# A change to a kernel

A Trainium2 kernel in raw Bass. Each change is traced through the code before it is run; then its result is given, and at the end why.

## The inputs

From the reference program:

~~~python
kernel_name = 'mk_adj_preln_d4_adj_r2_f03cf6'
~~~

The reference program's inputs, by name, type and shape:

~~~text
x: float32 [4096, 128]
adj: float32 [4096, 4096]
L0_gnn_W: float32 [128, 128]
L0_gnn_b: float32 [128]
L1_gnn_W: float32 [128, 128]
L1_gnn_b: float32 [128]
L2_gnn_weight: float32 [128, 128]
L2_gnn_a_l: float32 [128]
L2_gnn_a_r: float32 [128]
L2_gnn_b: float32 [128]
L3_gnn_gat_W: float32 [3, 128, 128]
L3_gnn_gat_a: float32 [3, 256, 1]
L3_gnn_edge_Wih: float32 [384, 128]
L3_gnn_edge_Whh: float32 [384, 128]
L3_gnn_edge_bih: float32 [384]
L3_gnn_edge_bhh: float32 [384]
L3_gnn_node_Wih: float32 [384, 128]
L3_gnn_node_Whh: float32 [384, 128]
L3_gnn_node_bih: float32 [384]
L3_gnn_node_bhh: float32 [384]
~~~

## The kernel

This version passes the check below. Parts that the changes do not touch are left out, as marked.

~~~python
import itertools
import math
from contextlib import ExitStack
import concourse.bass as bass
from concourse import mybir
from concourse.alu_op_type import AluOpType as ALU
ACT = mybir.ActivationFunctionType
AX = mybir.AxisListType
F32 = mybir.dt.float32
F32R = mybir.dt.float32r
BF16 = mybir.dt.bfloat16
I32 = mybir.dt.int32
FP8 = mybir.dt.float8e4
P = 128
N = 4096
T = N // P
W = 512
C = N // W
Q = W // P
G = T // Q
UNIT = Q * W
HEADS = 3
EPS = 1e-5
# ... lines 24 to 34 left out
SCORES = 2 * HEADS
# ... lines 36 to 41 stand in the diff
AHEAD = 2
EARLY = T - 2 * Q
PLACES = 3
MARGIN = 20.0
# ... lines 46 to 53 stand in the diff
NORM_STEPS, NORM_SUMS, NORM_EXP = 19, 3, 16
PREP_HEAD, PREP_PARTS, PREP_STEPS, PREP_ACT = 9, 2, 10, 8
SLOW_STEPS = 1
CELL_A, CELL_STEPS = 3, 6
def at(c, step, off, size):
    if isinstance(c, int):
        return slice(step * c + off, step * c + off + size)
    return bass.ds(c * step + off, size)
class Steps:
    def __init__(self, eng, sem, k, c):
        self.eng, self.sem, self.k, self.base, self.n = eng, sem, k, c * k, 0
    def inc(self, instruction):
        self.n += 1
        instruction.then_inc(self.sem, 1)
    def link(self, instruction):
        self.inc(instruction)
# ... lines 70 to 79 stand in the diff
            return ctx.enter_context(nc.sbuf_tensor(name, shape, dt))
        def sem(name):
            return ctx.enter_context(nc.semaphore(name))
# ... lines 83 to 85 left out
        bank = [ctx.enter_context(nc.psum_tensor(f"bank{i}", [P, W], F32)) for i in range(8)]
        a_lo = shared("a_lo", [P, G * UNIT], F32R)
        ring = sb("ring", [P, G * UNIT])
        x = sb("x", [P, N])
        s_hi = shared("s_hi", [P, N], F32R)
        reg1 = sb("reg1", [P, N])
        s_lo = shared("s_lo", [P, N], F32R)
        reg2 = sb("reg2", [P, N])
        h_hi = shared("h_hi", [P, N], F32R)
        reg3 = sb("reg3", [P, N + T])
        h_lo = shared("h_lo", [P, N], F32R)
        reg4 = sb("reg4", [P, N + W])
        a_hi = shared("a_hi", [P, 8192], F32R)
        work = sb("work", [P, 8192])
        outT = sb("outT", [P, W])
        hn = sb("hn", [P, W])
        hT = sb("hT", [P, W])
        wts = sb("wts", [P, 10 * P])
        gru = sb("gru", [P, 4 * 3 * P])
        cols = sb("cols", [P, 21])
        diag = sb("diag", [P, T])
        ident = sb("ident", [P, P])
        ident_r = sb("ident_r", [P, P], F32R)
        ones = sb("ones", [P, P])
# ... lines 110 to 114 left out
        b2all = sb("b2all", [P, P])
        wel = sb("wel", [P, P])
        wlr = sb("wlr", [P, 2])
        wa = sb("wa", [P, SCORES])
        gb = sb("gb", [P, 8])
        dinv0 = sb("dinv0", [P, T])
        dinv1 = sb("dinv1", [P, T])
# ... lines 122 to 124 left out
        bnst = sb("bnst", [P, C * 6])
        bnmv = sb("bnmv", [P, 6])
        elr = sb("elr", [P, 2 * T])
# ... lines 128 to 143 left out
        w0t, w1t, w2, w2t = (wts[:, i * P:(i + 1) * P] for i in range(4))
# ... lines 145 to 149 left out
        rows = reg4[0:1, 0:2 * P]
        degp = reg4[:, 512:512 + 2 * T]
        deg = reg4[:, 1024:1024 + 7 * T]
# ... lines 153 to 158 stand in the diff
        def gat_acc(c, i):
            b = (0, 5)[c % 2] + i // 2
            return bank[b][:, (i % 2) * 256:(i % 2) * 256 + P + 1]
        SP = 7680
# ... lines 163 to 165 left out
        def plus_minus(region, b):
            both = region[:, b * (UNIT // 2):(b + 1) * (UNIT // 2)]
# ... lines 168 to 173 left out
        SPLIT = (Q - WHOLE) * W
        def edge_hi(n):
            first = (MASKS - 1) * UNIT // 2 + (n % HIGHS) * SPLIT
# ... lines 177 to 181 left out
        VT = T * HEADS * WINDOWS
# ... lines 183 to 194 left out
        THREE = HEADS * W
# ... lines 196 to 213 left out
        LAST = HEADS - 1
# ... lines 215 to 219 left out
        def tile_high(n):
            first = THREE + cut_index(n) % PLACES * W
            return s_lo[:, first:first + W]
# ... lines 223 to 231 stand in the diff
        NODE = ("deg", "agg0", "agg1", "gat")
        s_ln, s_root, s_hturn, s_hT, s_proj, s_pkeep = (
            {p: sem(f"{p}_{what}") for p in NODE}
            for what in ("norm_steps", "norm_root", "h_turned", "hT_kept", "projected", "projection_kept"))
        s_pkeep_act = sem("agg1_projection_kept_act")
        s_scale = {p: sem(f"{p}_scale_steps") for p in ("agg0", "agg1")}
# ... lines 238 to 247 stand in the diff
        s_gmax, s_grelu, s_gexp, s_gy = sem("gat_max"), sem("gat_relu"), sem("gat_exp"), sem("gat_weights")
        s_gmm = s_mm["gat"]
        s_hkept = sem("gat_h_kept")
        s_fix = {p: sem(f"{p}_diagonal_cleared") for p in ("edge", "out")}
# ... lines 252 to 270 left out
        s_src, s_gm, s_ga, s_gv, s_ct, s_res = ({p: sem(f"{p}_{what}") for p in ("edge", "out")}
                                                for what in ("cell_source", "gates_multiplied", "gates_tanh",
                                                             "gates_steps", "cell_turned", "result"))
# ... lines 274 to 281 stand in the diff
                arrival[p, n] = landed[n % SLOTS[p]]
        def mask_load(n):
            if n < MLOADS:
# ... lines 285 to 290 stand in the diff
        def ring_at(p, g, off=0, size=UNIT, c=0):
            slot = (c * G + g) % SLOTS[p]
# ... lines 293 to 298 left out
        PARTS = ("edge", "out")
        def guards_loaded(c):
            return s_guards[c % 2], 16 * (c // 2 + 1)
# ... lines 302 to 326 stand in the diff
            def store_masks(n):
                sp.wait_ge(s_made, n + 1)
                sp.dma_start(masks_d[n * P:(n + 1) * P, :], made[n % MASKS][2]).then_inc(s_stored[n % MASKS], 16)
            def load_masks(n):
                b, _ = mask_load(n)
                if n < MASKS:
                    sp.wait_ge(s_mm["edge"], C * G)
                elif n < MLOADS + MASKS:
                    sp.wait_ge(s_mm["norm"], n - MASKS + 1)
                elif n < 2 * MLOADS:
                    sp.wait_ge(s_ct["edge"], C)
# ... lines 338 to 344 stand in the diff
                load("edge", n)
# ... lines 346 to 355 left out
            def spread(first_row, c, dst):
                return sp.dma_start(dst.rearrange("p (k i) -> p k i", k=HEADS),
                                    lines_d[first_row:first_row + HEADS, c * W:(c + 1) * W].unsqueeze(0)
                                    .to_broadcast([P, HEADS, W]))
# ... lines 360 to 401 left out
        def _(pool):
# ... lines 403 to 416 left out
        def _(act):
            def root(p, c):
                act.wait_ge(s_ln[p], c * LN_STEPS[p] + LN_ROOT[p])
                if p == "gat":
                    act.activation(rstd[:, Q:2 * Q], rstd[:, 0:Q], ACT.Ln).then_inc(s_log, 1)
                    act.wait_ge(s_log, c + 1)
# ... lines 423 to 458 stand in the diff
                tiles_ = slice(first, end)
# ... lines 460 to 476 stand in the diff
                    for g in range(G):
                        if c > 1 and g == 1:
                            finish_hT(p, c - 1)
                        if c > 1 and g == 4:
                            project_keep(p, c - 2)
                        if c > 0 and g == 3:
# ... lines 483 to 508 stand in the diff
                act.activation(reg2[:, at(c, W, -W, W)], bank[3][:, :], ACT.Copy).then_inc(s_hT["gat"], 1)
            def keep_h(c):
                act.wait_ge(s_ln["gat"], c * LN_STEPS["gat"])
                act.activation(reg1[:, at(c, W, -W, W)], hn[:, :], ACT.Relu).then_inc(s_hkept, 1)
# ... lines 513 to 711 left out
        def _(dve):
            def spread(ap, n, axis=2):
# ... lines 714 to 720 stand in the diff
                dve.memset(wconst[:, WINDOWS + b:WINDOWS + b + 1], float(WINDOWS - b))
            dve.wait_ge(s_pc, 3)
            dve.tensor_scalar(offdiag[:, :], ident[:, :], -1.0, 1.0, ALU.mult, ALU.add)
# ... lines 724 to 747 stand in the diff
                for q in range(Q):
                    last = dve.bn_stats(stats[:, q * 6:(q + 1) * 6], x[:, at(c, W, q * P, P)])
                s.link(last)
                hold(dve)
                for q in range(Q):
# ... lines 753 to 806 stand in the diff
                s.done()
            def bn_norm(g):
                if g:
                    dve.wait_ge(s_bnturn, g)
# ... lines 811 to 817 stand in the diff
                    last = dve.scalar_tensor_tensor(xq, bank[2][:, q * P:(q + 1) * P], dinv[:, at(c, Q, q - Q, 1)],
                                                    xq, ALU.mult, ALU.add)
# ... lines 820 to 852 stand in the diff
                            agg_project(p, c - 1)
                        if c > 0 and g == 6:
                            dve.wait_ge(s_hturn[p], c - 1)
                            s.inc(norm_out(s, p, c - 1, c))
                            s.done()
                        dve.wait_ge(s_ahi[p], n + 1)
# ... lines 859 to 872 stand in the diff
# ... lines 873 to 875 left out
            def gat_nodes_in(c, s):
                e = el02[:, at(c, Q, -Q, Q)]
                dve.wait_ge(s_mm["gat"], c * G)
# ... lines 879 to 886 left out
                for q in range(Q):
                    xq = x[:, at(c, W, q * P - W, P)]
# ... lines 889 to 902 left out
                s = Steps(dve, s_pkeep["gat"], U_STEPS, c - 1)
# ... lines 904 to 938 left out
                s = Steps(dve, s_ln["gat"], LN_STEPS["gat"], c - 1)
# ... lines 940 to 942 left out
                        sa = Steps(dve, s_ln["agg1"], LN_STEPS["agg1"], C - 1)
# ... lines 944 to 1048 left out
            s = Steps(dve, s_ln["gat"], LN_STEPS["gat"], C - 1)
# ... lines 1050 to 1056 left out
                    s = Steps(dve, s_gv["edge"], CELL_STEPS, c - 2)
# ... lines 1058 to 1074 left out
            s = Steps(dve, s_gv["edge"], CELL_STEPS, C - 2)
# ... lines 1076 to 1134 left out
            s = Steps(dve, s_gv["edge"], CELL_STEPS, C - 1)
# ... lines 1136 to 1261 left out
        def _(pe):
            def turn(dst, src, m=P):
# ... lines 1264 to 1272 stand in the diff
                                 start=True, stop=True)
# ... lines 1274 to 1282 stand in the diff
                    pe.wait_ge(s_hkept, c)
                    src = reg1[:, at(c, W, -W, W)]
# ... lines 1285 to 1302 stand in the diff
                    pe.wait_ge(s_pkeep_act, c - 1)
                    pe.matmul(bank[5][:, :], wel[:, :], hT[:, :], start=True, stop=True)
                    for q in range(Q):
                        pe.matmul(bank[6][:, 2 * q:2 * q + 2], hT[:, q * P:(q + 1) * P], wlr[:, :],
                                  start=True, stop=True)
                    for q in range(Q):
                        last = pe.matmul(bank[4][:, q * P:(q + 1) * P], hT[:, q * P:(q + 1) * P], w2,
                                         start=True, stop=True)
                else:
                    pe.wait_ge(s_pkeep_act, C)
                    pe.wait_ge(s_pkeep[p], (c - 1) * U_STEPS)
                    for q in range(Q):
# ... lines 1315 to 1329 stand in the diff
                    if c > 1:
                        pe.wait_ge(s_ne, (c - 2) * NORM_STEPS + NORM_SUMS)
                else:
                    pe.wait_ge(s_ln[p], (c - 1) * LN_STEPS[p])
                hold(pe)
                turn(bank[0 if p == "norm" and c == C else 2], outT, m).then_inc(s_turn[p], 1)
            def own_rows(acc, c):
                for q in range(Q):
                    t = c * Q + q
# ... lines 1339 to 1351 stand in the diff
                    for g in range(G):
# ... lines 1353 to 1364 stand in the diff
                        if c == 0 and g == 7 or c > 0 and g == 2:
# ... lines 1366 to 1375 left out
                        last.then_inc(s_mm[p], 1)
# ... lines 1377 to 1380 left out
                        if c > 0 and g == 5:
# ... lines 1382 to 1390 stand in the diff
                elif c == 1:
                    pe.wait_ge(s_pkeep_act, C)
                    pe.wait_ge(s_pkeep["agg1"], C)
                else:
                    pe.wait_ge(s_sum["agg1"], C)
                for g in range(G):
# ... lines 1397 to 1413 left out
                    if c > 1 and g == 4:
# ... lines 1415 to 1420 stand in the diff
                if g == 0:
                    if c > 1:
                        pe.wait_ge(s_sum["edge"], c - 1)
                        pe.wait_ge(s_src["edge"], c - 1)
                    elif c == 1:
                        pe.wait_ge(s_hT["gat"], C)
# ... lines 1427 to 1439 left out
                    part, tile = ring_at("edge", g, q * W, W, c=c), slice(t * P, (t + 1) * P)
# ... lines 1441 to 1636 left out
~~~

## The check

Each version is built for the chip and then run in the instruction-level simulator with its race detector on. The run must end, and the outputs must be finite and agree with the reference within bounds. A version can fail by a data race, a semaphore race, a deadlock, NaN or inf, wrong values, a read of memory that it has not written, or a refusal by the build. The simulator fills memory that was never written with NaN and refuses most reads of bytes that still belong to an earlier tile.

## Change 1, to the kernel above

~~~diff
--- before.py
+++ after.py
@@ -36,6 +36,9 @@
 RING_EDGE = 6
 RING_OUT = 4
 MASKS = 4
+UNIT_SLOTS = 6
+ROW_SLOTS = 5
+HALVES = 2 * T
 MLOADS = 8
 HIGHS = 3
 TILES = 7
@@ -46,8 +49,10 @@
 GBUFS = 3
 WINDOW_MIN = 2.3e-19
 ROUND = 12582912.0
-LN_STEPS = {"deg": 5, "agg0": 6, "agg1": 6, "gat": 10}
-LN_ROOT = {"deg": 3, "agg0": 4, "agg1": 4, "gat": 9}
+DEG_STEPS, DEG_ROOT = 5, 3
+LN_FIRST = 4
+LN_STEPS = {"agg0": 6, "agg1": 6, "gat": 10}
+LN_ROOT = {"agg0": 4, "agg1": 4, "gat": 9}
 GAT_TAKEN = 5
 U_STEPS = 7
 EDGE_STEPS = 4
@@ -70,10 +75,6 @@
         self.eng.wait_ge(self.sem, self.base + self.n)
     def done(self):
         assert self.n == self.k, (self.sem, self.n)
-def over_chunks(eng, body):
-    body(0, True)
-    with eng.Fori(1, C) as c:
-        body(c, False)
 def build(nc, x_d, rows_d, cols_d, diag_d, w_d, gru_d, col_d, row_d, masks_d, lines_d, xs_d, hs_d, out_d):
     with ExitStack() as ctx:
         def sb(name, shape, dt=F32):
@@ -153,6 +154,11 @@
         def gunit(g):
             b = g % GBUFS
             return work[:, b * UNIT:(b + 1) * UNIT]
+        first_stats, first_mv = reg4[:, 2048:2048 + 6 * T], reg4[:, 2304:2304 + 2 * T]
+        first_rstd, b0all = reg4[:, 2432:2432 + 3 * T], reg4[:, 2560:2560 + P]
+        first_hT = [hT[:, :], hn[:, :], outT[:, :]]
+        def layer_hn(c):
+            return (hn, outT)[c % 2]
         xw = reg3[:, :].rearrange("p (t f) -> p t f", f=P + 1)
         def by_dve(n):
             return 2 if n % 2 else 1
@@ -223,9 +229,11 @@
         def cell_state(p, c):
             return reg2[:, at(c, W, -W, W)] if p == "edge" else h_chunk
         s_passed = sem("waits_passed")
-        s_const, s_xin = sem("constants_loaded"), sem("x_loaded")
-        s_rows = [sem(f"row_tile_loaded{i}") for i in range(4)]
+        s_const, s_xin = sem("constants_loaded"), [sem(f"x_half_loaded{i}") for i in range(2)]
+        s_rows = [sem(f"row_half_loaded{i}") for i in range(G)]
+        s_gru = sem("cell_weights_loaded")
         s_unit = [sem(f"unit_loaded{i}") for i in range(G)]
+        s_gb = sem("gate_biases")
         s_pc, s_dc, s_pw, s_dw = sem("pool_constants"), sem("dve_constants"), sem("weights_made"), sem("weights_kept")
         s_degd, s_dega, s_degs = sem("degree_half_dve"), sem("degree_half_act"), sem("degree_steps")
         s_degr = sem("degree_root")
@@ -238,10 +246,10 @@
         s_log = sem("gat_norm_log")
         s_bnstat = sem("bn_statistics")
         s_bn, s_bnroot, s_bnnorm, s_bnturn = sem("bn_steps"), sem("bn_root"), sem("bn_normalised"), sem("bn_turned")
-        s_ahi, s_alo = ({p: sem(f"{p}_unit_{what}") for p in ("agg0", "agg1")} for what in ("high", "low"))
+        s_ahi, s_alo = ({p: sem(f"{p}_unit_{what}") for p in ("agg1",)} for what in ("high", "low"))
         PASSES = ("agg0", "agg1", "gat", "edge", "norm", "out")
         s_mm = {p: sem(f"{p}_unit_multiplied") for p in PASSES}
-        s_sum, s_turn = ({p: sem(f"{p}_{what}") for p in ("agg0", "agg1", "edge", "norm")}
+        s_sum, s_turn = ({p: sem(f"{p}_{what}") for p in ("agg1", "edge", "norm")}
                          for what in ("sum_kept", "sum_turned"))
         s_e02 = sem("gat_exponentials")
         s_xone, s_xscale = sem("gat_ones_column"), sem("gat_projection_scaled")
@@ -274,8 +282,9 @@
         s_store = sem("out_stored")
         def hold(eng):
             eng.sem_inc(s_passed, 1)
-        SLOTS = {"agg0": G, "agg1": G, "gat": G, "edge": RING_EDGE, "out": RING_OUT}
-        arrival, landed = {}, [0] * G
+        SLOTS = {"agg1": G, "gat": G, "edge": RING_EDGE, "out": RING_OUT}
+        arrival = {}
+        landed = [16 * len(range(slot, C * G, UNIT_SLOTS)) if slot < UNIT_SLOTS else 0 for slot in range(G)]
         for p in SLOTS:
             for n in range(C * G):
                 landed[n % SLOTS[p]] += 16
@@ -285,6 +294,21 @@
                 return n % MASKS, 16 * (n // MASKS + 1)
             b = n % MLOADS
             return b, 16 * (n // MLOADS + (2 if b < MASKS else 0))
+        def block_unit(g, c):
+            return g * C + c
+        def row_half(t, half):
+            slot = (2 * t + half) % ROW_SLOTS
+            if slot < G - UNIT_SLOTS:
+                return ring[:, (UNIT_SLOTS + slot) * UNIT:(UNIT_SLOTS + slot + 1) * UNIT]
+            slot -= G - UNIT_SLOTS - 1
+            return work[:, slot * UNIT:(slot + 1) * UNIT]
+        def row_summed(t, half):
+            if t < Q:
+                return s_dega, 2 * t + half + 1
+            return (s_dega, t + Q + 1) if half else (s_degd, t - Q + 1)
+        def block_slot(g, c):
+            n = block_unit(g, c)
+            return n % UNIT_SLOTS, 16 * (n // UNIT_SLOTS + 1)
         def loaded(p, c, g):
             n = c * G + g
             return s_unit[n % SLOTS[p]], arrival[p, n]
@@ -302,25 +326,40 @@
         block = ctx.enter_context(nc.Block())
         @block.sync
         def _(sp):
-            sp.dma_start(x[:, :].rearrange("p (t f) -> p t f", f=P),
-                         x_d.rearrange("(t p) f -> p t f", p=P)).then_inc(s_xin, 16)
-            for dst, src in ((wts, w_d), (cols, col_d), (rows, row_d), (gru, gru_d), (diag, diag_d)):
+            for i, half in enumerate((slice(0, T // 2), slice(T // 2, T))):
+                sp.dma_start(x[:, :].rearrange("p (t f) -> p t f", f=P)[:, half, :],
+                             x_d.rearrange("(t p) f -> p t f", p=P)[:, half, :]).then_inc(s_xin[i], 16)
+            for dst, src in ((cols, col_d), (rows, row_d), (wts, w_d), (diag, diag_d)):
                 sp.dma_start(dst[:, :], src).then_inc(s_const, 16)
-            for s in range(4):
-                sp.dma_start(ring[:, s * N:(s + 1) * N], rows_d[s * P:(s + 1) * P, :]).then_inc(s_rows[s], 16)
-            with sp.Fori(1, C) as c:
-                for s in range(4):
-                    sp.wait_ge(s_degd, c * 4 + (s - 3))
-                    sp.wait_ge(s_dega, c * 4 + (s - 3))
-                    sp.dma_start(ring[:, s * N:(s + 1) * N], rows_d[at(c, W, s * P, P), :]).then_inc(s_rows[s], 16)
-            user = {}
+            def load_row(r):
+                t, half = r // 2, r % 2
+                if r >= ROW_SLOTS:
+                    sp.wait_ge(*row_summed((r - ROW_SLOTS) // 2, (r - ROW_SLOTS) % 2))
+                sp.dma_start(row_half(t, half),
+                             rows_d[t * P:(t + 1) * P, half * UNIT:(half + 1) * UNIT]).then_inc(s_rows[r % G], 16)
+            def load_unit(u):
+                g, c = u // C, u % C
+                n, slot = c * G + g, u % UNIT_SLOTS
+                if u >= UNIT_SLOTS:
+                    sp.wait_ge(s_mm["agg0"], u - UNIT_SLOTS + 1)
+                sp.dma_start(ring[:, slot * UNIT:(slot + 1) * UNIT],
+                             cols_d[n * P:(n + 1) * P, :]).then_inc(s_unit[slot], 16)
+            for r in range(2 * Q):
+                load_row(r)
+            for u in range(C * G):
+                load_unit(u)
+                if u + 2 * Q < HALVES:
+                    load_row(u + 2 * Q)
+                if u == G:
+                    sp.dma_start(gru[:, :], gru_d).then_inc(s_gru, 16)
+            user = {u % UNIT_SLOTS: ("agg0", u) for u in range(C * G - UNIT_SLOTS, C * G)}
             def load(p, n):
                 slot = n % SLOTS[p]
                 if slot in user:
                     sp.wait_ge(*unit_read(*user[slot]))
                 else:
-                    sp.wait_ge(s_degd, T - 3 + slot // 2)
-                    sp.wait_ge(s_dega, T - 3 + slot // 2)
+                    sp.wait_ge(*row_summed(T - 1, 0))
+                    sp.wait_ge(*row_summed(T - 1, 1))
                 user[slot] = (p, n)
                 sp.dma_start(ring[:, slot * UNIT:(slot + 1) * UNIT],
                              cols_d[n * P:(n + 1) * P, :]).then_inc(s_unit[slot], 16)
@@ -338,7 +377,7 @@
                 else:
                     sp.wait_ge(s_mm["norm"], n - MLOADS + 1)
                 sp.dma_start(kept[b][2], masks_d[n * P:(n + 1) * P, :]).then_inc(s_mload[b], 16)
-            for p in ("agg0", "agg1", "gat"):
+            for p in ("agg1", "gat"):
                 for n in range(C * G):
                     load(p, n)
             for n in range(RING_EDGE):
@@ -423,36 +462,62 @@
                     act.activation(rstd[:, 2 * Q:3 * Q], rstd[:, Q:2 * Q], ACT.Exp, scale=-0.5).then_inc(s_root[p], 1)
                 else:
                     act.activation(rstd[:, Q:2 * Q], rstd[:, 0:Q], ACT.Sqrt).then_inc(s_root[p], 1)
-            def keep_hT(p, c, first, func):
-                act.wait_ge(s_hturn[p], c + 1)
-                if not first:
-                    act.wait_ge(s_proj[p], c)
-                elif p != "deg":
-                    act.wait_ge(s_proj[NODE[NODE.index(p) - 1]], C)
-                act.activation(hT[:, :], bank[3][:, :], func).then_inc(s_hT[p], 1)
-            def deg_body(c, first):
-                for s in range(4):
-                    act.wait_ge(s_rows[s], c * 16 + 16)
-                    if s or not first:
-                        act.wait_ge(s_dega, c * 4 + s)
-                    act.activation(work[:, 0:N // 2], ring[:, s * N + N // 2:(s + 1) * N], ACT.Copy,
-                                   accum_out=degp[:, at(c, 2 * Q, 2 * s + 1, 1)]).then_inc(s_dega, 1)
-                    if s == 0:
-                        root("deg", c)
-                    if s == 2:
-                        keep_hT("deg", c, first, ACT.Relu)
-            over_chunks(act, deg_body)
-            act.wait_ge(s_degs, 3)
-            act.activation(deg[:, 3 * T:5 * T], deg[:, T:3 * T], ACT.Sqrt).then_inc(s_degr, 1)
             def project_keep(p, c):
                 act.wait_ge(s_proj[p], c + 1)
                 if p == "agg0":
-                    act.activation(reg3[:, at(c, W, 0, W)], bank[4][:, :], ACT.Identity,
+                    act.activation(reg3[:, at(c, W, 0, W)], bank[c][:, :], ACT.Identity,
                                    bias=cols[:, 0:1]).then_inc(s_pkeep[p], 1)
                 else:
                     act.activation(xw[:, at(c, Q, 0, Q), 0:P], bank[4][:, :].rearrange("p (q f) -> p q f", q=Q), ACT.Copy)
                     act.activation(reg4[:, at(c, W, 0, W)], bank[5][:, :], ACT.Copy,
                                    scale=1 - SLOPE).then_inc(s_pkeep_act, 1)
+            def row_sum(t, half=1):
+                act.wait_ge(s_rows[2 * (t % Q) + half], 16 * (t // Q + 1))
+                _, count = row_summed(t, half)
+                if count > 1:
+                    act.wait_ge(s_dega, count - 1)
+                act.activation(work[:, 0:UNIT], row_half(t, half), ACT.Copy,
+                               accum_out=degp[:, 2 * t + half:2 * t + half + 1]).then_inc(s_dega, 1)
+            def degree_root(g):
+                act.wait_ge(s_degs, g * DEG_STEPS + DEG_ROOT)
+                d = deg[:, :].rearrange("p (s t) -> p s t", t=T)[:, :, g * Q:(g + 1) * Q]
+                act.activation(d[:, 3:5, :], d[:, 1:3, :], ACT.Sqrt).then_inc(s_degr, 1)
+            def support_hT(c):
+                act.wait_ge(s_hturn["deg"], c + 1)
+                if c >= 3:
+                    act.wait_ge(s_proj["deg"], c - 2)
+                act.activation(first_hT[c % 3], bank[c % 4][:, :], ACT.Relu).then_inc(s_hT["deg"], 1)
+            row_sum(0, 0)
+            row_sum(0, 1)
+            act.wait_ge(s_ln["deg"], 3)
+            act.activation(first_rstd[:, T:2 * T], first_rstd[:, 0:T], ACT.Sqrt).then_inc(s_root["deg"], 1)
+            row_sum(1, 0)
+            for c in range(C):
+                support_hT(c)
+                if c + 3 < 2 * Q:
+                    row_sum((c + 3) // 2, (c + 3) % 2)
+            degree_root(0)
+            for g in range(1, G):
+                for q in range(Q):
+                    row_sum(g * Q + q)
+                degree_root(g)
+            def layer_hT(c):
+                act.wait_ge(s_hturn["agg0"], c + 1)
+                act.wait_ge(s_proj["deg"] if c == 0 else s_proj["agg0"], c if c else C)
+                act.activation(hT[:, :], bank[c][:, :], ACT.Relu).then_inc(s_hT["agg0"], 1)
+            for c in range(C):
+                if c > 2:
+                    project_keep("agg0", c - 3)
+                if c > 1:
+                    layer_hT(c - 2)
+                root("agg0", c)
+            project_keep("agg0", C - 3)
+            layer_hT(C - 2)
+            project_keep("agg0", C - 2)
+            layer_hT(C - 1)
+            project_keep("agg0", C - 1)
+            act.wait_ge(s_bn, 2)
+            act.activation(bnmv[:, 3:4], bnmv[:, 2:3], ACT.Sqrt).then_inc(s_bnroot, 1)
             def exponentials(first, end):
                 act.wait_ge(s_pkeep["agg1"], end // Q)
                 v = elr[:, 2 * first:2 * end].rearrange("p (t h) -> p h t", h=2)
@@ -460,17 +525,17 @@
                 act.activation(el02[:, tiles_], v[:, 0, :], ACT.Exp, scale=SLOPE).then_inc(s_e02, 1)
                 act.activation(ew02[:, tiles_], v[:, 1, :], ACT.Exp, scale=SLOPE).then_inc(s_e02, 1)
                 act.activation(er08[:, tiles_], v[:, 1, :], ACT.Copy, scale=1 - SLOPE).then_inc(s_e02, 1)
-            for p in ("agg0", "agg1"):
+            for p in ("agg1",):
                 def finish_hT(p, c):
                     act.wait_ge(s_hturn[p], c)
-                    act.wait_ge(s_proj["deg" if p == "agg0" else "agg0"], C)
+                    act.wait_ge(s_proj["agg0"], C)
                     act.wait_ge(s_proj[p], c - 1)
                     act.activation(hT[:, :], bank[3][:, :], ACT.Relu).then_inc(s_hT[p], 1)
                 def keep_sum(p, c):
                     act.wait_ge(s_mm[p], c * G)
                     if c > 1:
                         act.wait_ge(s_turn[p], c - 1)
-                    elif p == "agg1":
+                    else:
                         act.wait_ge(s_bnturn, C)
                     act.activation(outT[:, :], bank[(c - 1) % 2][:, :], ACT.Copy).then_inc(s_sum[p], 1)
                 for c in range(C):
@@ -483,26 +548,17 @@
                             keep_sum(p, c)
                         if c > 0 and g == 5:
                             root(p, c - 1)
-                        if p == "agg1" and c == C - 1 and g == 6:
+                        if c == C - 1 and g == 6:
                             exponentials(0, EARLY)
                         act.wait_ge(*loaded(p, c, g))
                         if g >= 4 or c:
                             act.wait_ge(s_mm[p], c * G + (g - 3))
-                        elif p == "agg1":
-                            act.wait_ge(s_mm["agg0"], G * C - 3 + g)
                         elif g == 0:
                             act.wait_ge(s_dega, T)
                         act.activation(a_hi[:, (g % 4) * UNIT:(g % 4 + 1) * UNIT],
                                        ring[:, ring_at(p, g)], ACT.Copy).then_inc(s_ahi[p], 1)
                 finish_hT(p, C - 1)
                 keep_sum(p, C)
-                if p == "agg0":
-                    project_keep(p, C - 2)
-                    root(p, C - 1)
-                    finish_hT(p, C)
-                    project_keep(p, C - 1)
-                    act.wait_ge(s_bn, 2)
-                    act.activation(bnmv[:, 3:4], bnmv[:, 2:3], ACT.Sqrt).then_inc(s_bnroot, 1)
             act.wait_ge(s_pkeep_act, EARLY // Q)
             def store_hT(c):
                 act.wait_ge(s_hturn["gat"], c)
@@ -714,7 +770,7 @@
                 shape = [P, ap.shape[1]]
                 shape.insert(axis, n)
                 return ap.unsqueeze(axis).to_broadcast(shape)
-            s = Steps(dve, s_dc, 2, 0)
+            s = Steps(dve, s_dc, 1, 0)
             dve.memset(inv32[:, :], 1.0 / 32)
             for b in range(WINDOWS):
                 dve.memset(wconst[:, b:b + 1], STEP * b + LIFT)
@@ -724,24 +780,28 @@
             dve.tensor_copy(ident_r[:, :], ident[:, :])
             s.inc(dve.tensor_reduce(select[:, :], ident[:, :].rearrange("p (q m) -> p m q", q=Q)[:, 0:ECOLS, :],
                                     AX.X, ALU.add))
-            dve.wait_ge(s_const, 16 * 5)
-            for cell in range(2):
-                bi, bh = 9 + 6 * cell, 12 + 6 * cell
-                dve.tensor_tensor(gb[:, 4 * cell:4 * cell + 2], cols[:, bi:bi + 2], cols[:, bh:bh + 2], ALU.add)
-                dve.tensor_copy(gb[:, 4 * cell + 2:4 * cell + 3], cols[:, bi + 2:bi + 3])
-                last = dve.tensor_copy(gb[:, 4 * cell + 3:4 * cell + 4], cols[:, bh + 2:bh + 3])
-            s.link(last)
             s.done()
-            gb_v = gb[:, :].rearrange("p (c g) -> p c g", g=4)[:, :, 0:2]
-            s = Steps(dve, s_dw, 2, 0)
-            s.inc(dve.tensor_scalar(gb_v, gb_v, 0.5, None, ALU.mult))
-            dve.wait_ge(s_pw, 1)
-            dve.tensor_copy(wlr[:, :], bank[7][:, 0:2])
-            dve.tensor_copy(wel[:, :], bank[7][:, 0:1].to_broadcast([P, P]))
-            dve.tensor_copy(wa[:, :].rearrange("p (h k) -> p h k", h=2),
-                            bank[7][:, 2:2 + SCORES].rearrange("p (k h) -> p h k", h=2))
-            s.inc(dve.tensor_copy(b2all[:, :], bank[6][:, 0:P]))
-            s.done()
+            def constants():
+                dve.wait_ge(s_const, 16 * 4)
+                for cell in range(2):
+                    bi, bh = 9 + 6 * cell, 12 + 6 * cell
+                    dve.tensor_tensor(gb[:, 4 * cell:4 * cell + 2], cols[:, bi:bi + 2], cols[:, bh:bh + 2], ALU.add)
+                    dve.tensor_copy(gb[:, 4 * cell + 2:4 * cell + 3], cols[:, bi + 2:bi + 3])
+                    last = dve.tensor_copy(gb[:, 4 * cell + 3:4 * cell + 4], cols[:, bh + 2:bh + 3])
+                s = Steps(dve, s_gb, 1, 0)
+                s.link(last)
+                s.done()
+                gb_v = gb[:, :].rearrange("p (c g) -> p c g", g=4)[:, :, 0:2]
+                s = Steps(dve, s_dw, 2, 0)
+                s.inc(dve.tensor_scalar(gb_v, gb_v, 0.5, None, ALU.mult))
+                dve.wait_ge(s_pw, 1)
+                dve.tensor_copy(wlr[:, :], bank[7][:, 0:2])
+                dve.tensor_copy(wel[:, :], bank[7][:, 0:1].to_broadcast([P, P]))
+                dve.tensor_copy(wa[:, :].rearrange("p (h k) -> p h k", h=2),
+                                bank[7][:, 2:2 + SCORES].rearrange("p (k h) -> p h k", h=2))
+                dve.tensor_copy(b0all, bank[6][:, P:2 * P])
+                s.link(dve.tensor_copy(b2all[:, :], bank[6][:, 0:P]))
+                s.done()
             def per_tile(ap):
                 return ap.rearrange("p (q f) -> p q f", q=Q)
             def norm_in(s, c):
@@ -753,54 +813,96 @@
                     last = dve.bn_aggr(mv[:, q * 2:(q + 1) * 2], stats[:, q * 6:(q + 1) * 6])
                 s.link(last)
                 s.inc(dve.tensor_scalar(rstd[:, 0:Q], mv[:, 1:2 * Q:2], EPS, None, ALU.add))
-            def norm_out(s, p, c, cc):
+            def norm_out(s, p, c, cc, dst=hn):
                 dve.wait_ge(s_root[p], cc)
                 if p != "gat":
                     s.link(dve.reciprocal(rstd[:, 2 * Q:3 * Q], rstd[:, Q:2 * Q]))
                 for q in range(Q):
-                    last = dve.tensor_scalar(hn[:, q * P:(q + 1) * P], x[:, at(c, W, q * P, P)],
+                    last = dve.tensor_scalar(dst[:, q * P:(q + 1) * P], x[:, at(c, W, q * P, P)],
                                              mv[:, 2 * q:2 * q + 1], rstd[:, 2 * Q + q:2 * Q + q + 1],
                                              ALU.subtract, ALU.mult)
                 return last
-            dve.wait_ge(s_xin, 16)
-            def deg_body(c, first):
-                s = Steps(dve, s_ln["deg"], LN_STEPS["deg"], c)
-                for t in range(4):
-                    if t == 0:
-                        norm_in(s, c)
-                    if t == 1:
-                        if not first:
-                            dve.wait_ge(s_hturn["deg"], c)
-                        s.inc(norm_out(s, "deg", c, c + 1))
-                        s.done()
-                    dve.wait_ge(s_rows[t], c * 16 + 16)
-                    dve.tensor_reduce(degp[:, at(c, 2 * Q, 2 * t, 1)], ring[:, t * N:t * N + N // 2],
-                                      AX.X, ALU.add).then_inc(s_degd, 1)
+            def row_sum(t):
+                dve.wait_ge(s_rows[2 * (t % Q)], 16 * (t // Q + 1))
+                dve.tensor_reduce(degp[:, 2 * t:2 * t + 1], row_half(t, 0), AX.X, ALU.add).then_inc(s_degd, 1)
+            def degrees(g):
+                s = Steps(dve, s_degs, DEG_STEPS, g)
+                for half in range(2):
+                    dve.wait_ge(*row_summed((g + 1) * Q - 1, half))
+                tiles_ = slice(g * Q, (g + 1) * Q)
+                parts = degp[:, :].rearrange("p (t h) -> p h t", h=2)
+                d = [deg[:, i * T + g * Q:i * T + (g + 1) * Q] for i in range(5)]
+                both = deg[:, :].rearrange("p (s t) -> p s t", t=T)[:, :, tiles_]
+                s.link(dve.tensor_tensor(d[0], parts[:, 0, tiles_], parts[:, 1, tiles_], ALU.add))
+                s.link(dve.tensor_scalar(d[0], d[0], 1.0, None, ALU.add))
+                dve.tensor_scalar(d[2], d[0], 1.0e-30, None, ALU.max)
+                s.inc(dve.scalar_tensor_tensor(d[1], d[0], 0.0, d[0], ALU.is_equal, ALU.add))
+                dve.wait_ge(s_degr, g + 1)
+                s.link(dve.reciprocal(both[:, 5:7, :], both[:, 3:5, :]))
+                dve.scalar_tensor_tensor(dinv0[:, tiles_], d[0], 0.0, both[:, 5, :], ALU.not_equal, ALU.mult)
+                s.link(dve.scalar_tensor_tensor(dinv1[:, tiles_], d[0], 0.0, both[:, 6, :], ALU.is_gt, ALU.mult))
+                s.done()
+                dve.wait_ge(s_pkeep["deg"], g + 1)
+                dve.tensor_tensor(per_tile(reg1[:, g * W:(g + 1) * W]), per_tile(reg3[:, g * W:(g + 1) * W]),
+                                  spread(dinv0[:, tiles_], P), ALU.mult).then_inc(s_scale["agg0"], 1)
+            s = Steps(dve, s_ln["deg"], LN_FIRST + C, 0)
+            for t in range(T):
+                if t % (T // 2) == 0:
+                    dve.wait_ge(s_xin[t // (T // 2)], 16)
+                last = dve.bn_stats(first_stats[:, t * 6:(t + 1) * 6], x[:, t * P:(t + 1) * P])
+            s.link(last)
+            for t in range(T):
+                last = dve.bn_aggr(first_mv[:, 2 * t:2 * t + 2], first_stats[:, t * 6:(t + 1) * 6])
+            s.link(last)
+            s.inc(dve.tensor_scalar(first_rstd[:, 0:T], first_mv[:, 1:2 * T:2], EPS, None, ALU.add))
+            constants()
+            dve.wait_ge(s_root["deg"], 1)
+            s.link(dve.reciprocal(first_rstd[:, 2 * T:3 * T], first_rstd[:, T:2 * T]))
+            def support_keep(c):
                 dve.wait_ge(s_proj["deg"], c + 1)
-                dve.tensor_copy(reg3[:, at(c, W, 0, W)], bank[4][:, :]).then_inc(s_pkeep["deg"], 1)
-            over_chunks(dve, deg_body)
-            s = Steps(dve, s_degs, 5, 0)
-            dve.wait_ge(s_degd, T)
-            dve.wait_ge(s_dega, T)
-            degp_v = degp[:, :].rearrange("p (t h) -> p h t", h=2)
-            s.link(dve.tensor_tensor(deg[:, 0:T], degp_v[:, 0, :], degp_v[:, 1, :], ALU.add))
-            s.link(dve.tensor_scalar(deg[:, 0:T], deg[:, 0:T], 1.0, None, ALU.add))
-            dve.tensor_scalar(deg[:, 2 * T:3 * T], deg[:, 0:T], 1.0e-30, None, ALU.max)
-            s.inc(dve.scalar_tensor_tensor(deg[:, T:2 * T], deg[:, 0:T], 0.0, deg[:, 0:T], ALU.is_equal, ALU.add))
-            dve.wait_ge(s_degr, 1)
-            s.link(dve.reciprocal(deg[:, 5 * T:7 * T], deg[:, 3 * T:5 * T]))
-            dve.scalar_tensor_tensor(dinv0[:, :], deg[:, 0:T], 0.0, deg[:, 5 * T:6 * T], ALU.not_equal, ALU.mult)
-            s.link(dve.scalar_tensor_tensor(dinv1[:, :], deg[:, 0:T], 0.0, deg[:, 6 * T:7 * T], ALU.is_gt, ALU.mult))
+                dve.tensor_tensor(per_tile(reg3[:, c * W:(c + 1) * W]), per_tile(bank[4 + c % 4][:, :]),
+                                  spread(b0all, Q, 1), ALU.add).then_inc(s_pkeep["deg"], 1)
+            for c in range(C):
+                for t in range(c * Q, (c + 1) * Q):
+                    last = dve.tensor_scalar(reg2[:, t * P:(t + 1) * P], x[:, t * P:(t + 1) * P],
+                                             first_mv[:, 2 * t:2 * t + 1], first_rstd[:, 2 * T + t:2 * T + t + 1],
+                                             ALU.subtract, ALU.mult)
+                s.inc(last)
+                if c > 2:
+                    support_keep(c - 3)
             s.done()
-            def scale(p, g):
-                s = Steps(dve, s_scale[p], 3, g)
-                dinv = (dinv0 if p == "agg0" else dinv1)[:, g * Q:(g + 1) * Q]
-                if p == "agg0":
-                    src = reg3[:, g * W:(g + 1) * W]
-                else:
-                    dve.wait_ge(s_bnturn, g + 1)
-                    src = bank[2][:, :]
-                s.link(dve.tensor_tensor(per_tile(hn[:, :]), per_tile(src), spread(dinv, P), ALU.mult))
+            for c in range(C - 3, C):
+                support_keep(c)
+            degrees(0)
+            for g in range(1, G):
+                for q in range(Q):
+                    row_sum(g * Q + q)
+                degrees(g)
+            def layer_stats(c):
+                dve.wait_ge(s_pkeep["agg0"], c + 1)
+                dve.bn_stats(bnst[:, 6 * c:6 * c + 6], reg3[:, c * W:(c + 1) * W]).then_inc(s_bnstat, 1)
+            for c in range(C):
+                s = Steps(dve, s_ln["agg0"], LN_STEPS["agg0"], c)
+                dve.wait_ge(s_mm["agg0"], block_unit(G - 1, c) + 1)
+                for q in range(Q):
+                    xq = x[:, c * W + q * P:c * W + (q + 1) * P]
+                    last = dve.scalar_tensor_tensor(xq, bank[c][:, q * P:(q + 1) * P],
+                                                    dinv0[:, c * Q + q:c * Q + q + 1], xq, ALU.mult, ALU.add)
+                s.link(last)
+                norm_in(s, c)
+                if c > 3:
+                    layer_stats(c - 4)
+                if c > 1:
+                    dve.wait_ge(s_hturn["agg0"], c - 1)
+                s.inc(norm_out(s, "agg0", c, c + 1, layer_hn(c)))
+                s.done()
+            for c in range(C - 4, C):
+                layer_stats(c)
+            def scale(g):
+                s = Steps(dve, s_scale["agg1"], 3, g)
+                dve.wait_ge(s_bnturn, g + 1)
+                s.link(dve.tensor_tensor(per_tile(hn[:, :]), per_tile(bank[2][:, :]),
+                                         spread(dinv1[:, g * Q:(g + 1) * Q], P), ALU.mult))
                 s.link(dve.tensor_copy(s_hi[:, g * W:(g + 1) * W], hn[:, :]))
                 s.link(dve.tensor_tensor(s_lo[:, g * W:(g + 1) * W], hn[:, :],
                                         s_hi[:, g * W:(g + 1) * W].bitcast(F32), ALU.subtract))
@@ -811,7 +913,7 @@
                 dve.tensor_scalar(outT[:, :], reg3[:, g * W:(g + 1) * W], bnmv[:, 0:1], bnmv[:, 5:6],
                                   ALU.subtract, ALU.mult).then_inc(s_bnnorm, 1)
             def agg_nodes_in(p, c, s):
-                dinv = dinv0 if p == "agg0" else dinv1
+                dinv = dinv1
                 dve.wait_ge(s_turn[p], c)
                 for q in range(Q):
                     xq = x[:, at(c, W, q * P - W, P)]
@@ -820,33 +922,28 @@
                 s.link(last)
                 norm_in(s, c - 1)
             def agg_project(p, c):
-                if p == "agg0":
-                    dve.wait_ge(s_pkeep[p], c)
-                    dve.bn_stats(bnst[:, at(c, 6, -6, 6)], reg3[:, at(c, W, -W, W)]).then_inc(s_bnstat, 1)
-                else:
-                    dve.wait_ge(s_proj[p], c)
-                    dve.tensor_copy(elr[:, at(c, 2 * Q, -2 * Q, 2 * Q)], bank[6][:, 0:2 * Q]).then_inc(s_pkeep[p], 1)
-            for p in ("agg0", "agg1"):
-                if p == "agg1":
-                    s = Steps(dve, s_bn, 4, 0)
-                    dve.wait_ge(s_bnstat, C)
-                    s.link(dve.bn_aggr(bnmv[:, 0:2], bnst[:, :]))
-                    s.inc(dve.tensor_scalar(bnmv[:, 2:3], bnmv[:, 1:2], float(N) / (N - 1), None, ALU.mult))
-                    dve.wait_ge(s_bnroot, 1)
-                    s.link(dve.tensor_scalar(bnmv[:, 4:5], bnmv[:, 3:4], 1.0e-6, None, ALU.add))
-                    s.link(dve.reciprocal(bnmv[:, 5:6], bnmv[:, 4:5]))
-                    s.done()
-                    bn_norm(0)
+                dve.wait_ge(s_proj[p], c)
+                dve.tensor_copy(elr[:, at(c, 2 * Q, -2 * Q, 2 * Q)], bank[6][:, 0:2 * Q]).then_inc(s_pkeep[p], 1)
+            s = Steps(dve, s_bn, 4, 0)
+            dve.wait_ge(s_bnstat, C)
+            s.link(dve.bn_aggr(bnmv[:, 0:2], bnst[:, :]))
+            s.inc(dve.tensor_scalar(bnmv[:, 2:3], bnmv[:, 1:2], float(N) / (N - 1), None, ALU.mult))
+            dve.wait_ge(s_bnroot, 1)
+            s.link(dve.tensor_scalar(bnmv[:, 4:5], bnmv[:, 3:4], 1.0e-6, None, ALU.add))
+            s.link(dve.reciprocal(bnmv[:, 5:6], bnmv[:, 4:5]))
+            s.done()
+            bn_norm(0)
+            for p in ("agg1",):
                 for c in range(C):
                     s = Steps(dve, s_ln[p], LN_STEPS[p], c - 1)
-                    if p == "agg1" and c == 1:
+                    if c == 1:
                         dve.memset(xw[:, :, P:P + 1], 1.0).then_inc(s_xone, 1)
                     for g in range(G):
                         n = c * G + g
                         if c == 0:
-                            if p == "agg1" and g + 1 < G:
+                            if g + 1 < G:
                                 bn_norm(g + 1)
-                            scale(p, g)
+                            scale(g)
                         if c > 0 and g == 4:
                             agg_nodes_in(p, c, s)
                         if c > 1 and g == 5:
@@ -859,14 +956,6 @@
                         dve.tensor_tensor(a_lo[:, ring_at(p, g)], ring[:, ring_at(p, g)],
                                           a_hi[:, (g % 4) * UNIT:(g % 4 + 1) * UNIT].bitcast(F32),
                                           ALU.subtract).then_inc(s_alo[p], 1)
-                if p == "agg0":
-                    agg_project(p, C - 1)
-                    s = Steps(dve, s_ln[p], LN_STEPS[p], C - 1)
-                    agg_nodes_in(p, C, s)
-                    dve.wait_ge(s_hturn[p], C - 1)
-                    s.inc(norm_out(s, p, C - 1, C))
-                    s.done()
-                    agg_project(p, C)
             spv, smv = (a.rearrange("p (t e) -> p t e", e=EPAD) for a in (sp_all, sm_all))
             def clear_tables():
                 dve.wait_ge(s_mm["agg1"], G * C)
@@ -1264,9 +1353,11 @@
                 for q in range(Q):
                     last = pe.transpose(dst[:, q * m:(q + 1) * m], src[0:m, q * P:(q + 1) * P], ident[0:m, 0:m])
                 return last
-            pe.wait_ge(s_const, 16 * 5)
+            pe.wait_ge(s_const, 16 * 4)
             pe.wait_ge(s_pc, 3)
-            pe.matmul(bank[6][:, 0:P], ones[0:1, :], rows[0:1, P:2 * P], start=True, stop=True)
+            for layer, half in ((0, 1), (1, 0)):
+                pe.matmul(bank[6][:, layer * P:(layer + 1) * P], ones[0:1, :], rows[0:1, half * P:(half + 1) * P],
+                          start=True, stop=True)
             pe.matmul(bank[7][:, 0:2], w2t, cols[:, 1:3], start=True, stop=True)
             for k in range(HEADS):
                 last = pe.matmul(bank[7][:, 2 + 2 * k:4 + 2 * k], gat_wt[k], cols[:, 3 + 2 * k:5 + 2 * k],
@@ -1274,9 +1365,9 @@
             last.then_inc(s_pw, 1)
             def turn_h(p, c):
                 pe.wait_ge(s_ln[p], c * LN_STEPS[p])
-                if not (isinstance(c, int) and c == 1):
+                if c > 1:
                     pe.wait_ge(s_hT[p], c - 1)
-                elif p != "deg":
+                else:
                     pe.wait_ge(s_hT[NODE[NODE.index(p) - 1]], C)
                 src = hn
                 if p == "gat":
@@ -1285,18 +1376,7 @@
                 turn(bank[3], src).then_inc(s_hturn[p], 1)
             def project(p, c):
                 pe.wait_ge(s_hT[p], c)
-                if p == "deg":
-                    if not (isinstance(c, int) and c == 1):
-                        pe.wait_ge(s_pkeep[p], c - 1)
-                    for q in range(Q):
-                        o = bank[4][:, q * P:(q + 1) * P]
-                        pe.matmul(o, ones[0:1, :], rows[0:1, 0:P], start=True, stop=False)
-                        last = pe.matmul(o, hT[:, q * P:(q + 1) * P], w0t, start=False, stop=True)
-                elif p == "agg0":
-                    pe.wait_ge(s_pkeep["deg"], C)
-                    pe.wait_ge(s_pkeep[p], c - 1)
-                    last = pe.matmul(bank[4][:, :], w1t, hT[:, :], start=True, stop=True)
-                elif p == "agg1":
+                if p == "agg1":
                     pe.wait_ge(s_pkeep["agg0"], C)
                     pe.wait_ge(s_dw, 2)
                     pe.wait_ge(s_pkeep[p], c - 1)
@@ -1315,15 +1395,62 @@
                         last = pe.matmul(bank[4][:, q * SCORES:(q + 1) * SCORES], reg2[:, at(c, W, q * P - W, P)],
                                          wa[:, :], start=True, stop=True)
                 last.then_inc(s_proj[p], 1)
-            def deg_body(c, first):
-                turn_h("deg", c + 1)
-                project("deg", c + 1)
-            pe.wait_ge(s_ln["deg"], LN_STEPS["deg"])
-            turn(bank[3], hn).then_inc(s_hturn["deg"], 1)
-            project("deg", 1)
-            with pe.Fori(2, C + 1) as c:
-                turn_h("deg", c)
-                project("deg", c)
+            def support_turn(c):
+                pe.wait_ge(s_ln["deg"], LN_FIRST + c + 1)
+                if c >= 4:
+                    pe.wait_ge(s_hT["deg"], c - 3)
+                turn(bank[c % 4], reg2[:, c * W:(c + 1) * W]).then_inc(s_hturn["deg"], 1)
+            def support_project(c):
+                pe.wait_ge(s_hT["deg"], c + 1)
+                if c == 2:
+                    pe.wait_ge(s_dw, 2)
+                if c >= 4:
+                    pe.wait_ge(s_pkeep["deg"], c - 3)
+                for q in range(Q):
+                    last = pe.matmul(bank[4 + c % 4][:, q * P:(q + 1) * P], first_hT[c % 3][:, q * P:(q + 1) * P],
+                                     w0t, start=True, stop=True)
+                last.then_inc(s_proj["deg"], 1)
+            def block(g, c):
+                pe.wait_ge(s_scale["agg0"], g + 1)
+                slot, count = block_slot(g, c)
+                pe.wait_ge(s_unit[slot], count)
+                for q in range(Q):
+                    for i in range(Q):
+                        o, t = bank[c][:, i * P:(i + 1) * P], g * Q + q
+                        first = slot * UNIT + q * W + i * P
+                        last = pe.matmul(o, ring[:, first:first + P],
+                                         reg1[:, t * P:(t + 1) * P], start=t == 0 and i == 0,
+                                         stop=t == T - 1 and i == Q - 1)
+                    if q == 0 and g == c:
+                        for i in range(Q):
+                            t = c * Q + i
+                            pe.matmul(bank[c][:, i * P:(i + 1) * P], ident[:, :], reg1[:, t * P:(t + 1) * P],
+                                      start=False, stop=False)
+                last.then_inc(s_mm["agg0"], 1)
+            def layer_turn(c):
+                pe.wait_ge(s_ln["agg0"], (c + 1) * LN_STEPS["agg0"])
+                turn(bank[c], layer_hn(c)).then_inc(s_hturn["agg0"], 1)
+            def layer_project(c):
+                pe.wait_ge(s_hT["agg0"], c + 1)
+                pe.matmul(bank[c][:, :], w1t, hT[:, :], start=True, stop=True).then_inc(s_proj["agg0"], 1)
+            support_turn(0)
+            for c in range(C):
+                if c + 1 < C:
+                    support_turn(c + 1)
+                support_project(c)
+            pe.wait_ge(s_pkeep["deg"], C)
+            for g in range(G):
+                for c in range(C):
+                    block(g, c)
+                    if g == G - 1 and c > 2:
+                        layer_project(c - 3)
+                    if g == G - 1 and c > 1:
+                        layer_turn(c - 2)
+            layer_project(C - 3)
+            layer_turn(C - 2)
+            layer_project(C - 2)
+            layer_turn(C - 1)
+            layer_project(C - 1)
             def turn_sum(p, c, m=P):
                 pe.wait_ge(s_sum[p], c)
                 if p == "norm":
@@ -1339,13 +1466,13 @@
                     o = acc[:, q * P:(q + 1) * P]
                     pe.matmul(o, s_hi[:, t * P:(t + 1) * P], ident_r[:, :], start=False, stop=False)
                     pe.matmul(o, s_lo[:, t * P:(t + 1) * P], ident_r[:, :], start=False, stop=False)
-            for p in ("agg0", "agg1"):
+            for p in ("agg1",):
                 def turn_bn(g):
                     pe.wait_ge(s_bnnorm, g + 1)
                     if g:
                         pe.wait_ge(s_scale["agg1"], 3 * (g - 1) + 1)
                     else:
-                        pe.wait_ge(s_ln["agg0"], C * LN_STEPS["agg0"])
+                        pe.wait_ge(s_pkeep["agg0"], C)
                     turn(bank[2], outT).then_inc(s_bnturn, 1)
                 for c in range(C):
                     acc = bank[c % 2]
@@ -1353,12 +1480,10 @@
                         if g == 0:
                             if c > 1:
                                 pe.wait_ge(s_sum[p], c - 1)
-                            elif p == "agg1":
-                                pe.wait_ge(s_sum["agg0"], C - 1 + c)
                         if c == 0:
-                            if p == "agg1" and g == 0:
+                            if g == 0:
                                 turn_bn(0)
-                            if p == "agg1" and g + 1 < G:
+                            if g + 1 < G:
                                 turn_bn(g + 1)
                             pe.wait_ge(s_scale[p], 3 * (g + 1))
                         pe.wait_ge(s_alo[p], c * G + g + 1)
@@ -1382,9 +1507,6 @@
                             turn_h(p, c)
                 project(p, C - 1)
                 turn_sum(p, C)
-                if p == "agg0":
-                    turn_h(p, C)
-                    project(p, C)
             for c in range(C):
                 if c > 1:
                     pe.wait_ge(s_ln["gat"], (c - 2) * LN_STEPS["gat"] + GAT_TAKEN)
@@ -1415,6 +1537,7 @@
                         project("gat", c - 1)
             turn_h("gat", C - 1)
             project("gat", C - 1)
+            pe.wait_ge(s_gru, 16)
             def edge_unit(n):
                 c, g, b = n // G, n % G, n % MASKS
                 eacc, nacc = bank[c % 2], bank[2 + c % 2]
~~~

### Trace

1. Hunks in order.
- New constants UNIT_SLOTS=6, ROW_SLOTS=5, HALVES=64. LN_STEPS loses "deg"; DEG_STEPS=5, LN_FIRST=4.
- `over_chunks` goes. New views in reg4: stats, mv, rstd, b0all. `first_hT` cycles over hT, hn, outT; `layer_hn` alternates hn and outT.
- Semaphores: s_xin ×2, s_rows ×8, s_gru, s_gb added; agg0 high, low, sum and turn removed.
- `landed` is seeded; new row and block slot helpers.
- SP: x in halves, row halves and agg0 units interleaved, gru late.
- ACT, DVE, PE: degree, support and agg0 phases rewritten. agg0 accumulates in fp32 straight into eight banks, node-major.
- agg1 loses some of its agg0 waits; PE waits on s_gru before the edge pass.

2. Space in reg4 (4608 columns): rows 0-255, degp 512-575, deg 1024-1247, stats 2048-2239, mv 2304-2367, rstd 2432-2527, b0all 2560-2687. No two overlap. `row_half`: slots 0,1 are ring units 6,7; slots 2,3,4 are work units 1,2,3. ACT scratch is work unit 0, and agg0 units use ring 0-5. All disjoint.

3. Row semaphores. Load r signals s_rows[r%8], and the reader waits on 2*(t%4)+half with 16*(t//4+1): the same index. Slot reuse waits for r-5: r=5 waits s_dega 1, r=13 waits tile 4 half 0, s_degd 1. Can r+8 be in flight with r on one semaphore? Load r+8 waits for sum r+3, but load r+7 already waited for sum r+2, which has r's parity and, past the first group, r's engine, whose sums run in order. Among r<8 all are ACT's. So r had landed. Final counts: s_dega 8+28=36, s_degd 28, matching `row_summed(31, ...)`.

4. SP progress. Rows 0-7 need sums 0-2; ACT does 0 and 1, the root after s_ln 3 (x only), then 2. Units 0-5 are free. Row 13 needs DVE's tile 4, reached after `degrees(0)`, which needs rows 0-7. Unit 6 needs s_mm 1, so scale 1 and unit 0. Group g+1 needs row 8g+15, queued at u=8g+7, whose unit waits mm 8g+2, runnable with scale g+1. No cycle.

5. Unit semaphores. Unit u waits mm u-5, so u-6 was consumed; `block_slot` waits 16*(n//6+1). Seeds: slots 0-3 get 11 loads, 4-5 get 10, 6-7 none. The last six units, 58..63, occupy slots 4,5,0,1,2,3 as `user` records. agg1 slots 6,7 wait for both final row sums. The body of `unit_read` is left out.

6. Constants. s_const has four loads, with waits of 64. Bank 6 gets rows P:2P in its low half (b2, as before) and rows 0:P in P:2P, copied to b0all. A second start clears only bits, and nothing accumulates there. `support_project(2)` waits s_dw 2 before bank 6 is overwritten, and bank 7 follows. The s_dw steps count 2. Readers of s_dc 2 or s_const 80 in left-out lines cannot be seen.

7. First norm. Steps: link 1, link 2, inc 3, link 4, then eight incs make 12 = LN_FIRST+C. PE waits 5+c for reg2 chunk c. Bank c%4 at c=4 waits s_hT 1; bank 4+c%4 waits s_pkeep 1; `first_hT` at c=3 waits s_proj 1. Each wait names exactly the previous user.

8. Degrees. Steps 1, 2, 3, then ACT's Sqrt, then 4, 5; `done` holds. ACT waits 5g+3 and DVE waits s_degr g+1. The Sqrt reads rows 1:3 of deg and writes 3:5; reciprocal gives 5:7. ACT reaches `degree_root(0)` after row sum 7 and eight support copies, which need only PE and DVE work placed before `degrees(0)`. The scale reads reg3 after s_pkeep g+1 and writes reg1; s_scale becomes g+1.

9. lhsT holds adj[i,j] with j on the partitions and rhs is s[j,f], so bank c holds node-major sums. Do four column groups in one bank clear each other? `start=t == 0 and i == 0` fires once per bank; as the Trainium skill's PSUM page states, start clears the whole bank's bits on the 32-partition quadrants that the matmul writes, here all four, and later writes overwrite where clear. So i=1..3 overwrite at t=0 and add afterwards. The identity term comes once, at g==c after q=0's writes, with chunk c scaled. Regions i=0..2 get no stop of their own: the bank's one stop is on its last matmul, t=31 and i=3; that page says that on the chip last_mm behaves as flag 0. Before block(0,0), `s_pkeep["deg"], C` covers banks 4-7 and, through s_proj and s_hT, 0-3.

10. Layer tail, c=5: DVE waits mm 62 (block_unit(7,5)+1), steps 1-4, layer_stats(1) waiting pkeep 2, hturn 4, norm_out to outT. ACT: project_keep(2), layer_hT(3), root(5). PE: block(7,5), project(2), turn(3), where turn(3) needs ln 24. DVE finished chunk 3 before that. ACT's layer_hT(3) needs hturn 4, which precedes PE's later work. For c=7: norm_out waits hturn 6 = turn(5), issued in PE's loop. PE's tail 5,6,6,7,7 matches ACT's. No cycle.

11. WAR on that path. `layer_hn(c)` waits for turn c-2. Bank c: DVE reads before ln, PE turns, ACT reads, PE projects after s_hT, ACT keeps. hT waits on project c-1, at c=0 on s_proj deg 8. reg3 is overwritten after block(7,0), which needed scale 8, so every DVE read of it had ended.

12. agg1's lost waits. `turn_bn(0)` now waits s_pkeep agg0 8, so banks 0-7 are read out; banks 0 and 1 are first written later. reg1 as s_hi is written after s_bnturn 1, after all blocks. outT by bn_norm(0) follows s_bnstat 8, hence turn 7. ACT's `s_dega, T` is now below 36, raising the question of work units 0-3. degree_root(7) follows DVE's waits for s_dega 36 and s_degd 28, so all scratch writes and row reads have ended.

13. Operands: fp32 by fp32 matmuls, 128 columns; DVE takes one PSUM input per op; broadcasts are [P,4,128]. GpSimd gets no PSUM. Semaphores grow by three (+1, +4, +2, −4); the total is not visible.

14. Nothing printed breaks. The riskiest new access is the shared-bank accumulation, closed by the single start per bank and by the `s_pkeep["deg"], C` wait. Residual risk lies in left-out readers of changed counts or of reg4 and work early on. The forecast is that the version passes.

Verdict before the run: it passes the check (chance of passing: 83 in 100).

### Result

The version passed the check. It also gave the right result on a Trainium2 chip.

## Why change 1 passed

A near version failed with a semaphore race:

~~~text
SemaphoreRace: DVE (I-4840) waits for semaphore $102 x_loaded >= 16, which can be met by SP (I-52) (incremented it to 16) and also by SP (I-53) (incremented it to 32): on hardware the wait may pass after either.
~~~

From that version to this one:

~~~diff
--- before.py
+++ after.py
@@ -230,5 +230,5 @@
             return reg2[:, at(c, W, -W, W)] if p == "edge" else h_chunk
         s_passed = sem("waits_passed")
-        s_const, s_xin = sem("constants_loaded"), sem("x_loaded")
+        s_const, s_xin = sem("constants_loaded"), [sem(f"x_half_loaded{i}") for i in range(2)]
         s_rows = [sem(f"row_half_loaded{i}") for i in range(G)]
         s_gru = sem("cell_weights_loaded")
@@ -327,7 +327,7 @@
         @block.sync
         def _(sp):
-            for half in (slice(0, T // 2), slice(T // 2, T)):
+            for i, half in enumerate((slice(0, T // 2), slice(T // 2, T))):
                 sp.dma_start(x[:, :].rearrange("p (t f) -> p t f", f=P)[:, half, :],
-                             x_d.rearrange("(t p) f -> p t f", p=P)[:, half, :]).then_inc(s_xin, 16)
+                             x_d.rearrange("(t p) f -> p t f", p=P)[:, half, :]).then_inc(s_xin[i], 16)
             for dst, src in ((cols, col_d), (rows, row_d), (wts, w_d), (diag, diag_d)):
                 sp.dma_start(dst[:, :], src).then_inc(s_const, 16)
@@ -849,5 +849,5 @@
             for t in range(T):
                 if t % (T // 2) == 0:
-                    dve.wait_ge(s_xin, 16 if t == 0 else 32)
+                    dve.wait_ge(s_xin[t // (T // 2)], 16)
                 last = dve.bn_stats(first_stats[:, t * 6:(t + 1) * 6], x[:, t * P:(t + 1) * P])
             s.link(last)
~~~

The easiest place to break it is the x load, now split into two DMAs. SP issues both halves back to back with no wait between them. DVE's `bn_stats` over tiles 0 to 15 needs only the first half.

The near version put both halves on one semaphore and waited for `16 if t == 0 else 32`. Its message names DVE (I-4840) waiting for `x_loaded >= 16`, which SP (I-52) or SP (I-53) can meet. The two DMAs are unordered, so a count of 16 does not say which half landed. The Trainium skill's DMA page goes further: partial completions of two DMAs can together fill the count, and it asks for one semaphore per in-flight slot.

Here `.then_inc(s_xin[i], 16)` and `dve.wait_ge(s_xin[t // (T // 2)], 16)` give each half its own semaphore. Each count of 16 has one source.

The same rule fits `s_rows[r % G]`, where the slot-reuse waits in `load_row` order the loads that share an index. The four constant loads may share `s_const`, because the printed waits ask for the full `16 * 4`.

The trace in hindsight. The forecast was right. One detail is wrong: step 13 gives the matmuls 128 columns, but `layer_project` writes `bank[c][:, :]` from `hT[:, :]`, which is 512 columns, the limit of one bank, so nothing breaks. The trace did not test the decisive place: step 1 lists "s_xin ×2" and step 4 says "x only", but no step asks which half a wait of 16 proves. Steps 3 and 5 apply that question to rows and units.

Step 3 is thin at r=6: sum r+2 is sum 8, DVE's tile 4 half 0, while sum 6 is ACT's. `degrees(0)` closes it, since it waits for `s_dega` 8 before DVE's first `row_sum`.

Steps 5, 6 and 13 left `unit_read`, other readers of changed counts and the semaphore total open. The pass shows no failure from them in the simulated run, and the chip run gave the right result.

To carry over. When one load is split into several DMAs and a consumer starts on the first part, check that each partial wait can be met only by the DMA it needs: one semaphore per part, a wait for the full total, or a later part issued only after that wait or after the earlier part has landed.
